# A change to a kernel

A Trainium2 kernel in Tile for eight cores. Each change is traced through the code before it is run; then its result is given, and at the end why.

## The kernel

This version passes the check below. Parts that the changes do not touch are left out, as marked.

~~~python
import contextlib
import concourse.bass as bass
import concourse.tile as tile
from concourse import mybir
from concourse.masks import make_identity
from concourse.kernels.custom_comms.mesh import tile_mesh_allgather_device
BF = mybir.dt.bfloat16
HF = mybir.dt.float16
F32 = mybir.dt.float32
ALU = mybir.AluOpType
ACT = mybir.ActivationFunctionType
AX = mybir.AxisListType
GROUPS = [list(range(8))]
BIG = 3.0e38
NH = 2
TH = 2
HT = 256
NB = 4
def input_shard_spec():
    ax = ("core_a", "core_b", "hbm")
    return {"x": (ax, None, None), "ctx_1024": (ax, None, None)}
def kernel(tc, ins, outs):
    nc = tc.nc
    ins = {k: v[tuple(slice(None) for _ in v.shape)] for k, v in ins.items()}
    out = outs[0][:, :, :]
    with contextlib.ExitStack() as st:
        cst = st.enter_context(tc.sbuf_pool(name="cst", bufs=1))
        wk = st.enter_context(tc.sbuf_pool(name="wk", bufs=2))
        pbig = st.enter_context(tc.psum_pool(name="pbig", bufs=5))
        psm = st.enter_context(tc.psum_pool(name="psm", bufs=1))
        pya = st.enter_context(tc.psum_pool(name="pya", bufs=2))
        def big():
            return pbig.tile([128, 512], F32, name="big", tag="big")
# ... lines 34 to 37 left out
        def yacc():
            y = pya.tile([128, 512], F32, name="yacc", tag="yacc")
            return y[:, 0:HT].rearrange("p (t d) -> p t d", d=128)
        def yt():
            return pya.tile([128, 1024], HF, name="yt", tag="yacc")
        def c(shape, dt, name):
            return cst.tile(shape, dt, name=name, tag=name)
        def w(shape, dt, name, bufs=None):
            return wk.tile(shape, dt, name=name, tag=name, bufs=bufs)
        V, S, G, PE, SP = nc.vector, nc.scalar, nc.gpsimd, nc.tensor, nc.sync
        man = contextlib.ExitStack()
        man.enter_context(tc.manual_schedule(engines=None))
        ctx_s = c([128, NH, TH, 128], BF, "ctx_s")
        SP.dma_start(out=ctx_s[:], in_=ins["ctx_1024"].rearrange("b s d -> (b s) d").rearrange("(h p t) d -> p h t d", h=NH, t=TH))
        x_s = c([128, NH, TH, 128], BF, "x_s")
        SP.dma_start(out=x_s[:], in_=ins["x"].rearrange("b s d -> (b s) d").rearrange("(h p t) d -> p h t d", h=NH, t=TH))
        wg_s = c([128, 8], BF, "wg_s")
        S.dma_start(out=wg_s[:], in_=ins["L0_xattn_Wg"])
        brow = c([1, 4, 128], BF, "brow")
        S.dma_start(out=brow[0:1, 0, 0:8], in_=ins["L0_xattn_bg"].unsqueeze(0))
        w1 = c([128, 8, 512], BF, "w1")
        w1p = c([128, 8, 512], HF, "w1p")
        for g in range(4):
            SP.dma_start(out=w1[:, 2 * g:2 * g + 2, :], in_=ins["L0_xattn_W1"][2 * g:2 * g + 2].rearrange("e d f -> d e f"))
        G.dma_start(out=w1p[127:128, :, :], in_=ins["L0_xattn_b1"].unsqueeze(0))
        kx = c([128, NH * NB, 2, 2, 64], HF, "kx")
        vb = c([128, 32, 3, 2, 8], HF, "vb")
        oneb = c([128, 3, 2, 8], HF, "oneb")
        selc = c([128, 2, 2], F32, "selc")
        msc = c([128, 4], F32, "msc")
        wke = c([128, 2, 4, 2, 16], BF, "wke")
        wqe = c([128, 2, 4, 2, 16], BF, "wqe")
        bke = c([1, 2, 4, 2, 16], BF, "bke")
        bqe = c([1, 2, 4, 2, 16], BF, "bqe")
        nmx = [c([128, 2, 4, 32], HF, "nmx%d" % h) for h in range(NH)]
        onesl = c([1, 512], BF, "onesl")
        onesrow = c([1, 128], BF, "onesrow")
        dummy = c([128, 2], F32, "dummy")
        V.memset(dummy[:], 0.0)
        warm = c([128, 512], HF, "warm")
        V.memset(warm[:].bitcast(F32), 0.0)
        V.memset(onesrow[:], 1.0)
        V.memset(onesl[:], 1.0)
        V.memset(bke[:], 0.0)
        V.memset(bqe[:], 0.0)
        S.activation(out=dummy[:, 1:2], in_=dummy[:, 0:1], func=ACT.Exp)
# ... lines 84 to 86 left out
        G.affine_select(out=tm[:], in_=ident[:], compare_op=ALU.not_equal, fill=-1.0, base=-127, pattern=[[0, 128]], channel_multiplier=1)
        identh = c([128, 128], HF, "identh")
        make_identity(nc, identh[:])
        mhalf = c([128, TH], F32, "mhalf")
        V.memset(mhalf[:], -0.5)
        m8b = c([128, NH * TH, 8], F32, "m8b")
        V.memset(m8b[:], BIG)
        g8b = [c([128, TH, 8], F32, "g8b%d" % h) for h in range(NH)]
        for h in range(NH):
# ... lines 96 to 99 left out
        S.dma_start(out=g_s[:, 0:2], in_=ins["g_xattn"].partition_broadcast(128))
        S.dma_start(out=g_s[:, 2:4], in_=ins["g_ffn"].partition_broadcast(128))
        w2 = c([128, 32, 128], BF, "w2")
        w2v = ins["L0_xattn_W2"].rearrange("e f d -> (e f) d").rearrange("(p c) d -> p c d", c=32)
        SP.dma_start(out=w2[:, 0:8, :], in_=w2v[:, 0:8, :])
        SP.dma_start(out=w2[:, 8:32, :], in_=w2v[:, 8:32, :])
        SP.dma_start(out=b2r[0:128:16, :], in_=ins["L0_xattn_b2"])
        gw_s = c([32, 128], BF, "gw_s")
        SP.dma_start(out=gw_s[:], in_=ins["L0_ffn_gate_w"])
        gb_s = c([128, 32], BF, "gb_s")
        SP.dma_start(out=gb_s[:], in_=ins["L0_ffn_gate_bias"].partition_broadcast(128))
        wgn = c([128, 17, 128], BF, "wgn")
        wun = c([128, 17, 128], BF, "wun")
        wdn = c([128, 2048], BF, "wdn")
        wdsn = c([128, 128], BF, "wdsn")
        SP.dma_start(out=wgn[:, 0:16, :], in_=ins["L0_ffn_w_gate"].rearrange("e i d -> (e i) d").rearrange("(p c) d -> p c d", c=16))
        SP.dma_start(out=wun[:, 0:16, :], in_=ins["L0_ffn_w_up"].rearrange("e i d -> (e i) d").rearrange("(p c) d -> p c d", c=16))
# ... lines 117 to 122 stand in the diff
            SP.dma_start(out=wqkvo[:, i, :], in_=ins["L1_xattn_" + n])
        cols = c([128, 8], BF, "cols")
        SP.dma_start(out=brow[0:1, 3, :], in_=ins["L1_xattn_b_V"].unsqueeze(0))
        for be, n in ((bke, "b_K"), (bqe, "b_Q")):
# ... lines 127 to 136 stand in the diff
            dt = srcs[0].dtype
            idt = ident if dt == BF else identh
            p = (get or sm)(dt)
            pv = p[:].rearrange("p (n m) -> p n m", m=128)
            k, m = srcs[0].shape
            for i, s in enumerate(srcs):
                PE.transpose(out=pv[0:m, i, 0:k], in_=s, identity=idt[0:k, 0:k])
            evac(dst, pv[0:m, 0:len(srcs), 0:k])
        ev_dve = lambda o, i: V.tensor_copy(out=o, in_=i)
        ev_act = lambda o, i: S.copy(out=o, in_=i)
        NT = NH * TH
        wps = pya.tile([128, 512], F32, name="wps", tag="yacc")
# ... lines 149 to 164 stand in the diff
            xh = w([128, TH, 128], HF, "xh")
            for t in range(TH):
                V.tensor_scalar(out=xh[:, t, :], in0=src[:, t, :], scalar1=mv[:, t, 0:1], scalar2=rs[:, t:t + 1], op0=ALU.subtract, op1=ALU.mult)
            if one:
                V.memset(xh[:, :, 127:128], 1.0)
            return xh
        def tpose(srcs, get=None):
            dt = srcs[0].dtype
            idt = ident if dt == BF else identh
            p = (get or sm)(dt)
            pv = p[:].rearrange("p (n m) -> p n m", m=128)
            k, m = srcs[0].shape
            for i, s_ in enumerate(srcs):
                PE.transpose(out=pv[0:m, i, 0:k], in_=s_, identity=idt[0:k, 0:k])
            return pv[0:m, 0:len(srcs), 0:k]
        def ln_T(xh, get=None):
            return tpose([xh[:, t, :] for t in range(TH)], get)
        def ln_ev(ps, nm, ev):
            xT = w([128, TH, 128], HF, "xT" + nm)
            ev(xT[:], ps)
            return xT[:].rearrange("p t m -> p (t m)")
        ctxT = c([128, NH, TH, 128], BF, "ctxT")
        cps = tpose([ctx_s[:, h, t, :] for h in range(NH) for t in range(TH)])
        ev_act(ctxT[:].rearrange("p h t m -> p (h t) m"), cps)
        keep_warm(3)
        st1 = [ln_stats(x_s[:, h, :, :]) for h in range(NH)]
        lgp = sm()
        lgv = lgp[:, 0:NT * 8].rearrange("p (t e) -> p t e", e=8)
        for t in range(NT):
            PE.matmul(out=lgv[:, t, :], lhsT=ctxT[:, t // TH, t % TH, :], rhs=wg_s[:], start=True, stop=False)
            PE.matmul(out=lgv[:, t, :], lhsT=onesrow[:], rhs=brow[0:1, 0, 0:8], start=False, stop=True)
        xh1 = [None, None]
        xh1[0] = ln_norm(x_s[:, 0, :, :], st1[0], True)
        def fold(e):
            p = big()
            PE.matmul(out=p[:], lhsT=tm[:], rhs=w1[:, e, :], start=True, stop=True)
            ev_act(w1p[0:127, e, :], p[0:127, :])
        lg = c([128, NT, 8], F32, "lg")
        V.tensor_copy(out=lg[:], in_=lgv)
# ... lines 204 to 208 left out
        V.tensor_tensor(out=ex[:], in0=lg[:], in1=m8[:, :, 0:1].broadcast_to([128, NT, 8]), op=ALU.subtract)
        V.tensor_copy(out=m8b[:, :, 0:2], in_=m8[:, :, 0:2])
        fold(1)
        S.activation(out=ex[:], in_=ex[:], func=ACT.Exp)
        xT1 = [None, None]
        p = ln_T(xh1[0])
        xh1[1] = ln_norm(x_s[:, 1, :, :], st1[1], True)
# ... lines 216 to 218 left out
        xT1[0] = ln_ev(p, "1", ev_dve)
# ... lines 220 to 222 left out
        V.tensor_tensor(out=msk[:], in0=lg[:], in1=lgr[:], op=ALU.not_equal)
        p = ln_T(xh1[1])
        V.tensor_tensor(out=msk[:], in0=msk[:], in1=ex[:], op=ALU.mult)
        fold(4)
        s1 = c([128, NT], F32, "s1")
        V.tensor_reduce(out=s1[:], in_=msk[:], axis=AX.X, op=ALU.add)
        V.reciprocal(out=s1[:], in_=s1[:])
        xT1[1] = ln_ev(p, "1", ev_dve)
        V.tensor_tensor(out=msk[:], in0=msk[:], in1=s1[:].unsqueeze(2).broadcast_to([128, NT, 8]), op=ALU.mult)
        c1r = c([128, NT, 8, 16], HF, "c1r")
        V.tensor_copy(out=c1r[:].rearrange("p t e r -> p (t e) r"), in_=msk[:].rearrange("p t e -> p (t e)").unsqueeze(2).broadcast_to([128, NT * 8, 16]))
        fold(5)
        fold(6)
        cb1 = c([128, NT, 128], HF, "cb1")
        p = tpose([c1r[:, t, :, :].rearrange("p e r -> p (e r)") for t in range(NT)])
        ev_dve(cb1[:], p)
        fold(7)
        keep_warm(1)
        tg = c([128, 4], F32, "tg")
        G.memset(wke[:], 0.0)
        G.memset(wqe[:], 0.0)
        for h in range(NH):
            G.memset(nmx[h][:], 0.0)
        sv_ = selc[:].rearrange("p e h -> p (e h)")
        G.tensor_tensor(out=sv_, in0=ident[:, 16:20], in1=ident[:, 52:56], op=ALU.add)
        G.tensor_tensor(out=sv_, in0=sv_, in1=ident[:, 88:92], op=ALU.add)
        G.tensor_tensor(out=sv_, in0=sv_, in1=ident[:, 124:128], op=ALU.add)
        G.memset(vb[:].rearrange("p a e h d -> p (a e h d)").bitcast(F32), 0.0)
        G.memset(oneb[:], 0.0)
        G.memset(oneb[0:64, 0:3:2, 0, :], 1.0)
# ... lines 253 to 259 stand in the diff
            def second():
                q, hs = pend.pop(0)
                for f in range(2):
                    for t in range(TH):
# ... lines 264 to 269 stand in the diff
                for f in range(2):
                    PE.matmul(out=hv[:, f, :], lhsT=w1f[:, 2 * q + f::32], rhs=xT1[h], start=True, stop=True)
# ... lines 272 to 299 stand in the diff
        wuT = c([128, 17, 128], BF, "wuT")
        wdT = c([128, 17, 128], BF, "wdT")
        def prep2():
            S.activation(out=tg[:], in_=g_s[:], func=ACT.Tanh)
            ev_act(gwT[:].unsqueeze(1), tpose([gw_s[:]], bigt))
            yield
            k = 0
            for wn, wT, g0, g1 in ((wgn, wgT, 0, 8), (wun, wuT, 0, 8), (wgn, wgT, 8, 16), (wun, wuT, 8, 16),
                                   (wdn, wdT, 0, 8), (wdn, wdT, 8, 16), (wgn, wgT, 16, 17), (wun, wuT, 16, 17), (wdn, wdT, 16, 17)):
                if wn is wdn:
                    src = [wdsn[:]] if g0 == 16 else [wdn[:, i::16] for i in range(g0, g1)]
                else:
                    src = [wn[:, i, :] for i in range(g0, g1)]
                p = tpose(src, bigt)
                yield
                (ev_dve if k in (0, 2) else ev_act)(wT[:, g0:g1, :], p)
                k += 1
                yield
        def gate2(h, out):
            xv = x1[:, h, :, :]
            st_ = ln_stats(xv)
# ... lines 321 to 326 stand in the diff
            yield
            xT = ln_ev(p, "2", ev_dve)
            yield
            lp = sm()
            lv = lp[:, 0:TH * 32].rearrange("p (t e) -> p t e", e=32)
            for t in range(TH):
                PE.matmul(out=lv[:, t, :], lhsT=xT[:, t * 128:(t + 1) * 128], rhs=gwT[:], start=True, stop=True)
            out.append(xT)
            yield
            sc = w([128, TH, 32], F32, "sc")
# ... lines 337 to 342 stand in the diff
            sv = sb[:].rearrange("p t (g a b) -> p (t g) a b", a=2, b=2)
            NG = TH * 8
# ... lines 345 to 371 stand in the diff
            yield
            e8 = w([128, TH, 8], F32, "e8")
# ... lines 374 to 400 stand in the diff
            fin = []
            def second():
                oi, c0, n, aw = pend.pop(0)
                for k in range(n):
                    for t in range(TH):
                        PE.matmul(out=yv[:, t, :], lhsT=aw[:, k, t * 128:(t + 1) * 128], rhs=wdT[:, c0 + k, :],
                                  start=(oi == 0 and k == 0 and t == 0), stop=(oi == 8), skip_group_check=True)
            def finish():
                a, b, d = fin.pop(0)
                V.tensor_tensor(out=a[:], in0=b[:], in1=d[:], op=ALU.mult)
            for oi, (c0, c1_) in enumerate(order):
                n = c1_ - c0
                guv = [big()[:].rearrange("p (k t) -> p k t", k=2) for _ in range(2)]
# ... lines 414 to 445 stand in the diff
                G.tensor_copy(out=cdup[:, h * NB:(h + 1) * NB, :, t, :],
                              in_=ctxT[:, h, t, :].rearrange("p (b j) -> p b j", j=32).unsqueeze(2).broadcast_to([128, NB, 2, 32]))
        def prep3a():
            for wt, i in ((wke, 0), (wqe, 2)):
# ... lines 450 to 465 stand in the diff
                PE.matmul(out=vp[:], lhsT=onesrow[:], rhs=brow[0:1, 3, :].unsqueeze(1).broadcast_to([1, 4, 128]), start=True, stop=False, skip_group_check=True)
                for b in range(4):
                    bb = b4 * 4 + b
                    PE.matmul(out=vp[:, b * 128:(b + 1) * 128], lhsT=cdup[:, bb].rearrange("p a t j -> p (a t j)"), rhs=wqkvo[:, 1, :],
                              start=False, stop=(b == 3), skip_group_check=True)
                vv = vp[:].rearrange("p (bj e h d) -> p bj e h d", bj=16, e=2, h=2)
                yield
                for hh in range(2):
                    S.copy(out=vb[64 * hh:64 * hh + 64, b4 * 16:(b4 + 1) * 16, 0:3:2, hh, :], in_=vv[64 * hh:64 * hh + 64, :, :, hh, :])
                yield
# ... lines 476 to 498 stand in the diff
            for e in range(2):
                for b in range(NB):
                    for g in range(4):
# ... lines 502 to 511 stand in the diff
                for bp in range(2):
                    PE.matmul(out=qpv[:, e, bp * 128:(bp + 1) * 128], lhsT=nmx[h][:, bp].rearrange("p g x -> p (g x)"), rhs=identh[:],
# ... lines 514 to 560 stand in the diff
            ones_f = c([128, 128], F32, "ones_f")
            G.memset(ones_f[:], 1.0 / 65536.0)
            asum = c([128, 2], F32, "asum")
            for i, src in enumerate((f1n, f2n)):
                ab = w([128, 512], BF, "ab")
                S.activation(out=ab[:], in_=src[:], func=ACT.Abs, accum_out=asum[:, i:i + 1])
                yield
            scp = big()
            PE.matmul(out=scp[:, 0:2], lhsT=ones_f[:], rhs=asum[:], start=True, stop=True)
            yield
            thr = c([128, 4], F32, "thr")
            V.tensor_scalar(out=thr[:, 0:2], in0=scp[:, 0:2], scalar1=1e-8, scalar2=0.5, op0=ALU.max, op1=ALU.mult)
            V.tensor_scalar(out=thr[:, 2:4], in0=scp[:, 0:2], scalar1=1e-8, scalar2=-0.5, op0=ALU.max, op1=ALU.mult)
            fts = []
            for i, src in enumerate((f1n, f2n)):
                neg = w([128, 512], BF, "neg")
                V.tensor_scalar(out=neg[:], in0=src[:], scalar1=thr[:, 2 + i:3 + i], scalar2=None, op0=ALU.is_lt)
                ft = w([128, 512], BF, "ft")
                V.tensor_scalar(out=ft[:], in0=src[:], scalar1=thr[:, i:i + 1], scalar2=None, op0=ALU.is_gt)
                G.tensor_tensor(out=ft[:], in0=ft[:], in1=neg[:], op=ALU.subtract)
                fts.append(ft)
                yield
            yield
            yield
            for i, (ft, dst) in enumerate(((fts[0], f1T), (fts[1], f2T))):
                p = tpose([ft[:, k * 128:(k + 1) * 128] for k in range(4)] if i == 0 else [ft[:, k::4] for k in range(4)], bigt)
                yield
                ev_act(dst[:], p)
        mine = [c([128, TH, 128], BF, "mine%d" % h) for h in range(NH)]
        every = [c([128, 8, TH * 128], BF, "every%d" % h) for h in range(NH)]
        of = out.rearrange("b s d -> (b s) d").rearrange("(r h p t) d -> h r p t d", r=8, h=NH, t=TH)
        def ffn(h):
            xv = x3[:, h, :, :]
            st_ = ln_stats(xv)
            yield
            yield
            xh = ln_norm(xv, st_)
            yield
            p = ln_T(xh)
            yield
            xT = ln_ev(p, "4", ev_dve)
            yield
            gh = w([128, 4, HT], HF, "gh")
            for f in range(4):
                hp = big()
                PE.matmul(out=hp[:, 0:HT], lhsT=f1T[:, f, :], rhs=xT, start=True, stop=True)
                S.activation(out=gh[:, f, :], in_=hp[:, 0:HT], func=ACT.Gelu, bias=cols[:, 4 + f:5 + f])
            ov = yacc()
            for t in range(TH):
                PE.matmul(out=ov[:, t, :], lhsT=onesrow[:], rhs=brow[0:1, 2, :], start=(t == 0), stop=False, skip_group_check=True)
            for f in range(4):
                for t in range(TH):
                    PE.matmul(out=ov[:, t, :], lhsT=gh[:, f, t * 128:(t + 1) * 128], rhs=f2T[:, f, :], start=False, stop=(f == 3), skip_group_check=True)
            yield
            V.scalar_tensor_tensor(out=mine[h][:], in0=ov, scalar=tg[:, 3:4], in1=x3[:, h, :, :], op0=ALU.mult, op1=ALU.add)
        def send(h):
            tile_mesh_allgather_device(tc, every[h][:], mine[h][:].rearrange("p t d -> p (t d)"), "R p f -> S p R f", replica_groups=GROUPS)
            for r in range(8):
                (nc.sync if r % 2 else nc.scalar).dma_start(out=of[h, r], in_=every[h][:, r, :].rearrange("p (t d) -> p t d", t=TH))
        def step(g, n=1):
            for _ in range(n):
                if next(g, "end") == "end":
                    return False
            return True
        def chain(*gs):
            for g in gs:
                yield from g
        def run(*gs):
            for g in gs:
                while step(g):
# ... lines 631 to 667 stand in the diff
~~~

## The check

Each version is built for the chip and then run in the instruction-level simulator with its race detector on. The run must end, and the outputs must be finite and agree with the reference within bounds. A version can fail by a data race, a semaphore race, a deadlock, NaN or inf, wrong values, a read of memory that it has not written, or a refusal by the build. The simulator fills memory that was never written with NaN and refuses most reads of bytes that still belong to an earlier tile. Tile gives a tile its slot at its first write; tiles of one tag take their slots in the order in which the code first writes them, while other ready work may be reordered; a deadlock over slots is found when the kernel is built.

## Change 1, to the kernel above

~~~diff
--- before.py
+++ after.py
@@ -117,6 +117,10 @@
         SP.dma_start(out=wgn[:, 16, :], in_=ins["L0_ffn_sh_gate"])
         SP.dma_start(out=wun[:, 16, :], in_=ins["L0_ffn_sh_up"])
         SP.dma_start(out=wdsn[:], in_=ins["L0_ffn_sh_down"])
+        f1n = c([128, 512], BF, "f1n")
+        SP.dma_start(out=f1n[:], in_=ins["L1_ffn_W1"].rearrange("(p c) d -> p (c d)", c=4))
+        f2n = c([128, 512], BF, "f2n")
+        SP.dma_start(out=f2n[:], in_=ins["L1_ffn_W2"])
         SP.dma_start(out=wdn[:].rearrange("p (e i) -> p e i", i=64), in_=ins["L0_ffn_w_down"].rearrange("e h i -> h e i"))
         wqkvo = c([128, 4, 128], BF, "wqkvo")
         for i, n in enumerate(("W_K", "W_V", "W_Q", "W_O")):
@@ -127,10 +131,6 @@
             for e in range(2):
                 SP.dma_start(out=be[0:1, e, :, 0, :], in_=ins["L1_xattn_" + n].rearrange("(g e c) -> e g c", g=4, e=2)[e].unsqueeze(0))
         SP.dma_start(out=cols[:, 4:8], in_=ins["L1_ffn_b1"].rearrange("(p c) -> p c", c=4))
-        f1n = c([128, 512], BF, "f1n")
-        SP.dma_start(out=f1n[:], in_=ins["L1_ffn_W1"].rearrange("(p c) d -> p (c d)", c=4))
-        f2n = c([128, 512], BF, "f2n")
-        SP.dma_start(out=f2n[:], in_=ins["L1_ffn_W2"])
         SP.dma_start(out=brow[0:1, 1, :], in_=ins["L1_xattn_b_O"].unsqueeze(0))
         SP.dma_start(out=brow[0:1, 2, :], in_=ins["L1_ffn_b2"].unsqueeze(0))
         def transposes(dst, srcs, evac, get=None):
@@ -149,16 +149,21 @@
         def keep_warm(n):
             for _ in range(n):
                 PE.matmul(out=wps[:], lhsT=warm[:, 0:128], rhs=warm[:], start=True, stop=True)
-        def ln_stats(src):
-            stt = w([128, TH, 6], F32, "bnst")
-            mv = w([128, TH, 2], F32, "bnmv")
-            rs = w([128, TH], F32, "bnrs")
-            for t in range(TH):
-                V.bn_stats(out=stt[:, t, :], in_=src[:, t, :])
+        stp = [c([128, TH, 9], F32, "stp%d" % i) for i in range(4)]
+        for q_ in stp:
+            V.memset(q_[:], 0.0)
+            V.memset(q_[:, :, 8:9], 128.0 * 1e-5)
+        lnk = [0]
+        def ln_stats(src, pieces=False):
+            stt = stp[lnk[0] % 4]
+            lnk[0] += 1
+            mv = w([128, TH, 2], F32, "bnmv", 3)
+            rs = w([128, TH], F32, "bnrs", 3)
+            for t in range(TH):
+                V.bn_stats(out=stt[:, t, 0:6], in_=src[:, t, :])
             for t in range(TH):
                 V.bn_aggr(out=mv[:, t, :], in_=stt[:, t, :])
-            G.tensor_scalar(out=rs[:], in0=mv[:, :, 1], scalar1=1e-5, scalar2=None, op0=ALU.add)
-            G.tensor_tensor(out=rs[:], in0=rs[:], in1=mhalf[:], op=ALU.pow)
+            G.tensor_tensor(out=rs[:], in0=mv[:, :, 1], in1=mhalf[:], op=ALU.pow)
             return mv, rs
         def ln_norm(src, st_, one=False):
             mv, rs = st_
@@ -253,7 +258,7 @@
         G.memset(oneb[64:128, 0:3:2, 1, :], 1.0)
         w1f = w1p[:].rearrange("p e f -> p (e f)")
         x1 = c([128, NH, TH, 128], F32, "x1")
-        def moe1(h):
+        def moe1(h, plan):
             yv = yacc()
             cb = cb1[:, h * TH:(h + 1) * TH, :].rearrange("p t m -> p (t m)").unsqueeze(1).broadcast_to([128, 2, HT])
             pend = []
@@ -264,6 +269,9 @@
                         PE.matmul(out=yv[:, t, :], lhsT=hs[:, f, t * 128:(t + 1) * 128], rhs=w2[:, 2 * q + f, :], start=False,
                                   stop=(q == 15 and f == 1), skip_group_check=True)
             fin = []
+            def finish():
+                a, b = fin.pop(0)
+                V.tensor_tensor(out=a[:], in0=b[:], in1=cb, op=ALU.mult)
             for q in range(16):
                 hp = big()
                 hv = hp[:].rearrange("p (f t) -> p f t", f=2)
@@ -272,28 +280,32 @@
                 if q == 1:
                     for t in range(TH):
                         PE.matmul(out=yv[:, t, :], lhsT=cb1[:, h * TH + t, :], rhs=b2r[:], start=(t == 0), stop=False, skip_group_check=True)
-                hs = w([128, 2, HT], HF, "hs", 6)
-                if q % 5 in (0, 2):
+                hs = w([128, 2, HT], HF, "hs", 7)
+                old = len(fin)
+                if plan[q] == "D":
                     V.scalar_tensor_tensor(out=hs[:], in0=hv, scalar=0.0, in1=cb, op0=ALU.max, op1=ALU.mult)
                 else:
-                    hr = w([128, 2, HT], HF, "hr", 5)
+                    hr = w([128, 2, HT], HF, "hr", 6)
                     S.activation(out=hr[:], in_=hv, func=ACT.Relu)
-                    fin.append((hs, hr))
-                if fin and (len(fin) > 1 or q % 5 in (0, 2)):
-                    a, b = fin.pop(0)
-                    V.tensor_tensor(out=a[:], in0=b[:], in1=cb, op=ALU.mult)
+                    if plan[q] == "P":
+                        G.tensor_tensor(out=hs[:], in0=hr[:], in1=cb, op=ALU.mult)
+                    else:
+                        fin.append((hs, hr))
+                yield
+                if old:
+                    finish()
                 pend.append((q, hs))
-                if len(pend) > 3:
+                if len(pend) > 4:
                     second()
                 yield
             while fin:
-                a, b = fin.pop(0)
-                V.tensor_tensor(out=a[:], in0=b[:], in1=cb, op=ALU.mult)
+                finish()
             while len(pend) > 1:
                 second()
-            yield
+                yield
             second()
-            V.scalar_tensor_tensor(out=x1[:, h, :, :], in0=yv, scalar=tg[:, 0:1], in1=x_s[:, h, :, :], op0=ALU.mult, op1=ALU.add)
+            for t in range(TH):
+                V.scalar_tensor_tensor(out=x1[:, h, t, :], in0=yv[:, t, :], scalar=tg[:, 0:1], in1=x_s[:, h, t, :], op0=ALU.mult, op1=ALU.add)
         x2 = c([128, NH, TH, 128], F32, "x2")
         gwT = c([128, 32], BF, "gwT")
         wgT = c([128, 17, 128], BF, "wgT")
@@ -321,6 +333,7 @@
             yield
             yield
             yield
+            yield
             xh = ln_norm(xv, st_)
             yield
             p = ln_T(xh)
@@ -337,6 +350,7 @@
             S.activation(out=sc[:], in_=lv, func=ACT.Tanh, scale=0.5)
             yield
             V.tensor_scalar(out=sc[:], in0=sc[:], scalar1=0.5, scalar2=0.5, op0=ALU.mult, op1=ALU.add)
+            yield
             sb = w([128, TH, 32], F32, "sb")
             V.tensor_tensor(out=sb[:], in0=sc[:], in1=gb_s[:].unsqueeze(1).broadcast_to([128, TH, 32]), op=ALU.add)
             yield
@@ -345,27 +359,35 @@
             mx = w([128, NG, 2], F32, "mx")
             mn = w([128, NG, 2], F32, "mn")
             V.tensor_tensor(out=mx[:], in0=sv[:, :, :, 0], in1=sv[:, :, :, 1], op=ALU.max)
+            yield
             V.tensor_tensor(out=mn[:], in0=sv[:, :, :, 0], in1=sv[:, :, :, 1], op=ALU.min)
+            yield
             t1 = w([128, NG], F32, "t1")
             t2 = w([128, NG], F32, "t2")
             t3 = w([128, NG], F32, "t3")
             gs = w([128, TH, 8], F32, "gs")
             V.tensor_tensor(out=t1[:], in0=mx[:, :, 0], in1=mx[:, :, 1], op=ALU.max)
+            yield
             V.tensor_tensor(out=t2[:], in0=mx[:, :, 0], in1=mx[:, :, 1], op=ALU.min)
+            yield
             V.tensor_tensor(out=t3[:], in0=mn[:, :, 0], in1=mn[:, :, 1], op=ALU.max)
             yield
             V.tensor_tensor(out=t2[:], in0=t2[:], in1=t3[:], op=ALU.max)
+            yield
             V.tensor_tensor(out=gs[:].rearrange("p t g -> p (t g)"), in0=t1[:], in1=t2[:], op=ALU.add)
+            yield
             g8 = w([128, TH, 8], F32, "g8")
             gr = w([128, TH, 8], F32, "gr")
             for t in range(TH):
                 V.max(out=g8[:, t, :], in_=gs[:, t, :])
-            yield
+                yield
             V.tensor_copy(out=g8b[h][:, :, 0:4], in_=g8[:, :, 0:4])
+            yield
             for t in range(TH):
                 V.match_replace(out=gr[:, t, :], in_to_replace=g8b[h][:, t, :], in_values=gs[:, t, :], imm_value=-BIG)
-            yield
+                yield
             V.tensor_tensor(out=gr[:], in0=gr[:], in1=gs[:], op=ALU.not_equal)
+            yield
             mk = w([128, TH, 32], F32, "mk")
             V.tensor_tensor(out=mk[:].rearrange("p t (g a) -> p (t g) a", a=4), in0=sb[:].rearrange("p t (g a) -> p (t g) a", a=4),
                             in1=gr[:].rearrange("p t g -> p (t g)").unsqueeze(2).broadcast_to([128, NG, 4]), op=ALU.mult)
@@ -374,27 +396,33 @@
             er = w([128, TH, 32], F32, "er")
             for t in range(TH):
                 V.max(out=e8[:, t, :], in_=mk[:, t, :])
+                yield
             for t in range(TH):
                 V.match_replace(out=er[:, t, :], in_to_replace=e8[:, t, :], in_values=mk[:, t, :], imm_value=-BIG)
-            yield
+                yield
             V.tensor_tensor(out=er[:], in0=er[:], in1=mk[:], op=ALU.not_equal)
+            yield
             V.tensor_tensor(out=er[:], in0=er[:], in1=sc[:], op=ALU.mult)
             yield
             s2 = w([128, TH], F32, "s2")
             V.tensor_reduce(out=s2[:], in_=er[:], axis=AX.X, op=ALU.add)
+            yield
             V.tensor_scalar(out=s2[:], in0=s2[:], scalar1=1e-20, scalar2=0.4, op0=ALU.add, op1=ALU.mult)
+            yield
             V.reciprocal(out=s2[:], in_=s2[:])
             yield
             V.tensor_tensor(out=er[:], in0=er[:], in1=s2[:].unsqueeze(2).broadcast_to([128, TH, 32]), op=ALU.mult)
+            yield
             c2r = w([128, TH, 32, 4], HF, "c2r")
             V.tensor_copy(out=c2r[:].rearrange("p t e r -> p (t e) r"), in_=er[:].rearrange("p t e -> p (t e)").unsqueeze(2).broadcast_to([128, TH * 32, 4]))
             yield
             p = tpose([c2r[:, t, :, :].rearrange("p e r -> p (e r)") for t in range(TH)])
+            yield
             yield
             cb2 = w([128, TH, 128], HF, "cb2")
             ev_dve(cb2[:], p)
             out.append(cb2[:].rearrange("p t m -> p (t m)").unsqueeze(1).broadcast_to([128, 2, HT]))
-        def moe2(h, xT, cb2, pool):
+        def moe2(h, xT, cb2, plan, last=None):
             yv = yacc()
             order = [(16, 17)] + [(i, i + 2) for i in range(0, 16, 2)]
             pend = []
@@ -414,32 +442,40 @@
                 for i, wT in enumerate((wgT, wuT)):
                     for k in range(n):
                         PE.matmul(out=guv[i][:, k, :], lhsT=wT[:, c0 + k, :], rhs=xT, start=True, stop=True)
-                sg = w([128, 2, HT], HF, "sg", 5)
+                sg = w([128, 2, HT], HF, "sg", 6)
                 S.activation(out=sg[:, 0:n, :], in_=guv[0][:, 0:n, :], func=ACT.Silu)
-                aw = w([128, 2, HT], HF, "aw", 5)
+                if oi == 8 and last is not None:
+                    last()
+                aw = w([128, 2, HT], HF, "aw", 6)
                 if c0 == 16:
+                    yield
                     V.tensor_tensor(out=aw[:, 0:n, :], in0=guv[1][:, 0:n, :], in1=sg[:, 0:n, :], op=ALU.mult)
+                    yield
                 else:
-                    av = w([128, 2, HT], HF, "av", 5)
-                    if oi % 2 == 0:
+                    av = w([128, 2, HT], HF, "av", 6)
+                    how = plan[oi - 1]
+                    if how != "D":
                         uh = w([128, 2, HT], HF, "uh", 4)
                         S.copy(out=uh[:], in_=guv[1])
-                        (G if oi in pool else V).tensor_tensor(out=av[:], in0=uh[:], in1=cb2, op=ALU.mult)
-                    else:
-                        V.tensor_tensor(out=av[:], in0=guv[1], in1=cb2, op=ALU.mult)
+                    yield
+                    if len(fin) > 1:
+                        finish()
+                        yield
+                    (G if how == "P" else V).tensor_tensor(out=av[:], in0=(guv[1] if how == "D" else uh[:]), in1=cb2, op=ALU.mult)
                     fin.append((aw, av, sg))
-                if len(fin) > 1:
-                    finish()
+                    yield
                 pend.append((oi, c0, n, aw))
-                if len(pend) > 2:
+                if len(pend) > 3:
                     second()
                 yield
             while fin:
                 finish()
+                yield
+            while len(pend) > 1:
+                second()
             second()
-            yield
-            second()
-            V.scalar_tensor_tensor(out=x2[:, h, :, :], in0=yv, scalar=tg[:, 2:3], in1=x1[:, h, :, :], op0=ALU.mult, op1=ALU.add)
+            for t in range(TH):
+                V.scalar_tensor_tensor(out=x2[:, h, t, :], in0=yv[:, t, :], scalar=tg[:, 2:3], in1=x1[:, h, t, :], op0=ALU.mult, op1=ALU.add)
         cdup = c([128, 8, 2, TH, 32], BF, "cdup")
         for h in range(NH):
             for t in range(TH):
@@ -450,16 +486,17 @@
                 G.tensor_copy(out=wt[:, :, :, 0, :], in_=wqkvo[:, i, :].rearrange("p (g e c) -> p e g c", g=4, e=2))
             V.tensor_reduce(out=msc[:], in_=ident[:].rearrange("p (g x d) -> p x g d", x=4, d=8), axis=AX.XY, op=ALU.add)
         def prep3():
+            cb_ = ctxT[:].rearrange("p h t (b j) -> p h b t j", b=NB)
             for e in range(2):
                 kp = big()
-                PE.matmul(out=kp[:], lhsT=wke[:, e].rearrange("p g z c -> p (g z c)"), rhs=ctxT[:].rearrange("p h t m -> p (h t m)"), start=True, stop=False)
-                PE.matmul(out=kp[:], lhsT=bke[0:1, e].rearrange("p g z c -> p (g z c)"), rhs=onesl[:], start=False, stop=True)
-                kv = kp[:].rearrange("p (h t b j) -> p h b t j", h=NH, t=TH, b=NB)
+                for h in range(NH):
+                    PE.matmul(out=kp[:, h * HT:(h + 1) * HT], lhsT=wke[:, e].rearrange("p g z c -> p (g z c)"), rhs=cb_[:, h], start=(h == 0), stop=False, skip_group_check=True)
+                PE.matmul(out=kp[:], lhsT=bke[0:1, e].rearrange("p g z c -> p (g z c)"), rhs=onesl[:], start=False, stop=True, skip_group_check=True)
+                yield
                 yield
                 for i in range(2):
-                    for h in range(NH):
-                        S.activation(out=kx[:, h * NB:(h + 1) * NB, e, i, :].rearrange("p b (t j) -> p b t j", t=TH), in_=kv[:, h],
-                                     func=ACT.Identity, scale=msc[:, i:i + 1], bias=selc[:, e, i:i + 1])
+                    S.activation(out=kx[:, :, e, i, :], in_=kp[:].rearrange("p (b k) -> p b k", k=64), func=ACT.Identity, scale=msc[:, i:i + 1], bias=selc[:, e, i:i + 1])
+                    yield
                     yield
             for b4 in range(2):
                 vp = big()
@@ -476,23 +513,26 @@
         x3 = c([128, NH, TH, 128], F32, "x3")
         def attn_q(h, out):
             xv = x2[:, h, :, :]
-            st_ = ln_stats(xv)
-            yield
-            yield
-            xh = ln_norm(xv, st_)
-            yield
-            p = ln_T(xh)
-            yield
-            xT = ln_ev(p, "3", ev_dve)
-            yield
             qps = pya.tile([128, 512], F32, name="yacc", tag="yacc")
             qpv = qps[:].rearrange("p (e m) -> p e m", e=2)
+            for e in range(2):
+                PE.matmul(out=qpv[:, e, :], lhsT=bqe[0:1, e].rearrange("p g z c -> p (g z c)"), rhs=onesl[:, 0:HT], start=(e == 0), stop=False, skip_group_check=True)
+            st_ = ln_stats(xv)
+            yield
+            yield
+            xh = ln_norm(xv, st_)
+            yield
+            p = ln_T(xh)
+            yield
+            xT = ln_ev(p, "3", ev_dve)
+            yield
             xb = xT.rearrange("p (t b j) -> p b t j", t=TH, b=NB)
             for e in range(2):
-                PE.matmul(out=qpv[:, e, :], lhsT=wqe[:, e].rearrange("p g z c -> p (g z c)"), rhs=xb, start=(e == 0), stop=False, skip_group_check=True)
-                PE.matmul(out=qpv[:, e, :], lhsT=bqe[0:1, e].rearrange("p g z c -> p (g z c)"), rhs=onesl[:, 0:HT], start=False, stop=True, skip_group_check=True)
+                PE.matmul(out=qpv[:, e, :], lhsT=wqe[:, e].rearrange("p g z c -> p (g z c)"), rhs=xb, start=False, stop=True, skip_group_check=True)
+            yield
             q0 = w([128, 2, NB, 64], HF, "q0")
-            S.copy(out=q0[:].rearrange("p e b q -> p (e b q)"), in_=qps[:])
+            S.copy(out=q0[:, 0].rearrange("p b q -> p (b q)"), in_=qpv[:, 0])
+            V.tensor_copy(out=q0[:, 1].rearrange("p b q -> p (b q)"), in_=qpv[:, 1])
             yield
             nm = w([128, 2, 4, 4], HF, "nm")
             sps = [big() for g in range(4)]
@@ -502,10 +542,10 @@
                         PE.matmul(out=sps[g][64 * (b % 2):64 * (b % 2) + 64, (2 * (b // 2) + e) * 128:(2 * (b // 2) + e + 1) * 128],
                                   lhsT=q0[32 * g:32 * g + 32, e, b, :], rhs=kx[32 * g:32 * g + 32, h * NB + b, e].rearrange("p i k -> p (i k)"),
                                   start=True, stop=True, skip_group_check=True, tile_position=(32 * g, 64 * (b % 2)))
+            yield
             for g in range(4):
                 V.tensor_reduce(out=nm[:, :, g, :], in_=sps[g][:].rearrange("p (a x k) -> p a x k", a=2, k=64), axis=AX.X, op=ALU.max, negate=True)
-                if g % 2:
-                    yield
+                yield
             V.tensor_copy(out=nmx[h][:, :, :, 16:32], in_=nm[:].rearrange("p a g x -> p a (g x)").unsqueeze(2).broadcast_to([128, 2, 4, 16]))
             yield
             for e in range(2):
@@ -514,47 +554,55 @@
                               start=False, stop=True, skip_group_check=True)
             yield
             qx = w([128, 2, NB, 64], HF, "qx")
-            S.copy(out=qx[:].rearrange("p e b q -> p (e b q)"), in_=qps[:])
+            S.copy(out=qx[:, 0].rearrange("p b q -> p (b q)"), in_=qpv[:, 0])
+            (V.tensor_copy if h == 0 else S.copy)(out=qx[:, 1].rearrange("p b q -> p (b q)"), in_=qpv[:, 1])
             out.append(qx)
+            yield
         def attn_s(h, qx):
             sps = [big() for g in range(4)]
-            for e in range(2):
-                for b in range(NB):
-                    for g in range(4):
-                        PE.matmul(out=sps[g][:, (e * NB + b) * 64:(e * NB + b + 1) * 64], lhsT=kx[32 * g:32 * g + 32, h * NB + b, e].rearrange("p i k -> p (i k)"),
-                                  rhs=qx[32 * g:32 * g + 32, e, b, :], start=True, stop=True, skip_group_check=True, tile_position=(32 * g, 0))
-            pts = []
-            for g in range(4):
-                pT = w([128, 2, NB, 64], HF, "pT", 5)
-                S.activation(out=pT[:].rearrange("p e b q -> p (e b q)"), in_=sps[g][:], func=ACT.Exp, scale=float(8.0 ** -0.5))
-                pts.append(pT)
-                if g % 2:
-                    yield
-            cs = pya.tile([128, 512], F32, name="yacc", tag="yacc")
-            cv = cs[:].rearrange("p (s b q) -> p s b q", s=2, b=NB)
-            for e in range(2):
-                for g in range(4):
-                    PE.matmul(out=cs[32 * g:32 * g + 32, HT:2 * HT], lhsT=oneb[:, e:e + 2].rearrange("p e h d -> p (e h d)"),
-                              rhs=pts[g][:, e].rearrange("p b q -> p (b q)"), start=(e == 0), stop=(e == 1), skip_group_check=True, tile_position=(0, 32 * g))
+            spv = [p[:].rearrange("p (a e b q) -> p a e b q", a=2, e=2, b=2) for p in sps]
             for b in range(NB):
                 for e in range(2):
                     for g in range(4):
-                        PE.matmul(out=cv[32 * g:32 * g + 32, 0, b, :], lhsT=vb[:, (h * NB + b) * 4 + g, e:e + 2].rearrange("p e h d -> p (e h d)"),
-                                  rhs=pts[g][:, e, b, :], start=False, stop=(e == 1), skip_group_check=True, tile_position=(0, 32 * g))
-            yield
+                        PE.matmul(out=spv[g][:, b // 2, e, b % 2, :], lhsT=kx[32 * g:32 * g + 32, h * NB + b, e].rearrange("p i k -> p (i k)"),
+                                  rhs=qx[32 * g:32 * g + 32, e, b, :], start=True, stop=True, skip_group_check=True, tile_position=(32 * g, 0))
+            yield
+            cs = pya.tile([128, 512], F32, name="yacc", tag="yacc")
+            cv = cs[:].rearrange("p (s b q) -> p s b q", s=2, b=NB)
+            cT = w([128, TH, NB, 32], HF, "cT")
             rc = w([128, HT], F32, "rc")
-            V.reciprocal(out=rc[:], in_=cs[:, HT:2 * HT])
-            cT = w([128, TH, NB, 32], HF, "cT")
-            V.tensor_tensor(out=cT[:].rearrange("p t b j -> p b t j"), in0=cv[:, 0].rearrange("p b (t j) -> p b t j", t=TH),
-                            in1=rc[:].rearrange("p (b t j) -> p b t j", b=NB, t=TH), op=ALU.mult)
-            yield
+            pts = [[], []]
+            for a in range(2):
+                for g in range(4):
+                    pT = w([128, 2, 2, 64], HF, "pT", 16)
+                    S.activation(out=pT[:], in_=spv[g][:, a], func=ACT.Exp, scale=float(8.0 ** -0.5))
+                    pts[a].append(pT)
+            yield
+            for a in range(2):
+                for e in range(2):
+                    for g in range(4):
+                        PE.matmul(out=cs[32 * g:32 * g + 32, HT + 128 * a:HT + 128 * (a + 1)], lhsT=oneb[:, e:e + 2].rearrange("p e h d -> p (e h d)"),
+                                  rhs=pts[a][g][:, e].rearrange("p b q -> p (b q)"), start=(a == 0 and e == 0), stop=(e == 1), skip_group_check=True, tile_position=(0, 32 * g))
+                for b in range(2):
+                    for e in range(2):
+                        for g in range(4):
+                            PE.matmul(out=cv[32 * g:32 * g + 32, 0, 2 * a + b, :], lhsT=vb[:, (h * NB + 2 * a + b) * 4 + g, e:e + 2].rearrange("p e h d -> p (e h d)"),
+                                      rhs=pts[a][g][:, e, b, :], start=False, stop=(e == 1), skip_group_check=True, tile_position=(0, 32 * g))
+                yield
+            for a in range(2):
+                V.reciprocal(out=rc[:, 128 * a:128 * (a + 1)], in_=cs[:, HT + 128 * a:HT + 128 * (a + 1)])
+                V.tensor_tensor(out=cT[:, :, 2 * a:2 * a + 2, :].rearrange("p t b j -> p b t j"), in0=cv[:, 0, 2 * a:2 * a + 2, :].rearrange("p b (t j) -> p b t j", t=TH),
+                                in1=rc[:, 128 * a:128 * (a + 1)].rearrange("p (b t j) -> p b t j", b=2, t=TH), op=ALU.mult)
+                yield
             ov = sm()
             o2 = ov[:, 0:HT].rearrange("p (t d) -> p t d", t=TH)
             for t in range(TH):
                 PE.matmul(out=o2[:, t, :], lhsT=onesrow[:], rhs=brow[0:1, 1, :], start=True, stop=False, skip_group_check=True)
                 PE.matmul(out=o2[:, t, :], lhsT=cT[:, t].rearrange("p b j -> p (b j)"), rhs=wqkvo[:, 3, :], start=False, stop=True, skip_group_check=True)
             yield
-            V.scalar_tensor_tensor(out=x3[:, h, :, :], in0=o2, scalar=tg[:, 1:2], in1=x2[:, h, :, :], op0=ALU.mult, op1=ALU.add)
+            for t in range(TH):
+                V.scalar_tensor_tensor(out=x3[:, h, t, :], in0=o2[:, t, :], scalar=tg[:, 1:2], in1=x2[:, h, t, :], op0=ALU.mult, op1=ALU.add)
+            yield
         f1T = c([128, 4, 128], BF, "f1T")
         f2T = c([128, 4, 128], BF, "f2T")
         def prep4():
@@ -631,37 +679,63 @@
                     pass
         def weave(main, *sides):
             q = 0
+            due = [0.0] * len(sides)
             while step(main):
-                for g, q0_, n in sides:
+                for i, (g, q0_, n) in enumerate(sides):
                     if q >= q0_:
-                        step(g, n)
+                        due[i] += n
+                        while due[i] >= 1:
+                            step(g)
+                            due[i] -= 1
                 q += 1
-        ax = chain(prep2(), prep3())
         def late(n, f):
             for _ in range(n):
                 yield
             f()
-        weave(moe1(0), (ax, 3, 1), (late(9, prep3a), 0, 1))
+        ax = chain(prep2(), prep4(), prep3())
+        weave(moe1(0, "DAPDAPADPADAPADA"), (ax, 5, 0.5), (late(20, prep3a), 0, 1))
         ga, gb = [], []
         g0 = gate2(0, ga)
-        weave(moe1(1), (g0, 0, 1), (ax, 0, 1))
-        run(ax, g0)
-        ax = prep4()
+        weave(moe1(1, "DAPDAPADPADAPADA"), (g0, 0, 1), (ax, 0, 0.7))
+        run(g0, ax)
         g1 = gate2(1, gb)
-        weave(moe2(0, *ga, pool=(2, 4, 6)), (g1, 0, 2), (ax, 2, 1))
+        weave(moe2(0, *ga, plan="PPAPPAPP"), (g1, 0, 1.5))
         run(g1)
         qa, qb = [], []
         a0 = attn_q(0, qa)
-        weave(moe2(1, *gb, pool=(2, 4, 6)), (a0, 0, 1), (ax, 0, 1))
-        run(a0, ax)
+        def table(func):
+            S.activation(out=dummy[:, 1:2], in_=dummy[:, 0:1], func=func)
+        weave(moe2(1, *gb, plan="PAPAPAPA", last=lambda: table(ACT.Exp)), (a0, 0, 0.6))
+        run(a0)
         a1 = attn_q(1, qb)
+        s0 = attn_s(0, *qa)
+        f0 = ffn(0)
+        step(a1)
+        step(s0, 2)
+        step(a1, 5)
+        step(s0, 2)
+        step(a1, 1)
+        step(a1, 1)
+        step(a1, 5)
         step(a1, 2)
-        weave(attn_s(0, *qa), (a1, 0, 1))
-        f0 = ffn(0)
-        weave(a1, (f0, 0, 1))
-        weave(attn_s(1, *qb), (f0, 0, 1))
+        s1_ = attn_s(1, *qb)
+        step(s1_, 2)
+        step(s0, 2)
+        step(s0, 2)
+        step(s1_, 1)
+        step(f0, 1)
+        step(s1_, 1)
+        step(f0, 2)
+        step(s1_, 1)
+        step(f0, 1)
+        step(s1_, 1)
+        step(f0, 1)
+        step(s1_, 2)
+        step(f0, 1)
+        f1 = ffn(1)
+        step(f1, 1)
         run(f0)
-        run(ffn(1))
+        run(f1)
         man.close()
         send(0)
         send(1)
~~~

### Trace

1. The diff in order.
   - The f1n and f2n DMAs move ahead of wdn.
   - `ln_stats`: four constant tiles `stp0..3` of [128,2,9] replace bnst; `bn_aggr` reads 9 columns; the add of eps is gone; bnmv/bnrs have 3 slots.
   - moe1: a per-q plan, `hs` 7 slots, `hr` 6, `pend` up to 4, more yields, x1 written per t.
   - gate2: yields only.
   - moe2: a plan, `sg`/`aw`/`av` 6 slots, a delayed finish, a table call on `dummy`.
   - prep3: kp in (h b t j) column order.
   - attn_q: qps seeded with the bias first; q0 and qx copied in halves by S and V (qx of h=1 by S alone).
   - attn_s: split into halves `a`, `pT` of [128,2,2,64] with 16 slots.
   - The driver: fractional `due` counts and a hand-written step order.

2. LayerNorm statistics. Does column 6..8 hold something undefined? `V.memset(q_[:], 0.0)` fills all 18 floats, then `q_[:, :, 8:9]` becomes 128e-5. `bn_stats` rewrites 0:6 only. As triples of (count, mean, count·variance), the third is (0, 0, 128·1e-5). It adds nothing to count 128 or the mean, and adds 1e-5 to the variance after division by 128. That equals the removed add. The Trainium skill does not say what the triple's layout is; six columns for the two halves of a row is consistent with it. There are eight calls on four tiles, and each `bn_aggr` directly follows its `bn_stats`, so reuse overwrites nothing still needed. The pow on G takes SBUF operands.

3. moe1 trips, with plan "DAPDAPADPADAPADA" (16 letters). q=0 is D: V writes hs0. q=1 is A: fin=[1], old=0. q=2 is P: old=1, G writes hs2, and after the yield finish writes hs1. So hs2 takes its slot before hs1. `second()` for q runs at q+4, when five are pending, and a finish comes at q+1, so every hs is written before PE reads it. At most about six are unreleased against seven slots. At q=15 (A) the tail `while fin` finishes it, then four remaining seconds run. The yv seed with `start=(t == 0)` at q==1 precedes the first second (q=4). This closes.

4. moe2 trips. oi=0 writes aw0 directly. oi=1 and 2 fill fin. oi=3 finishes 1, then second(0). oi=4 finishes 2, then second(1). At oi=8 finish(6) and second(5) run, and fin=[7,8], pend=[6,7,8] drain afterwards. Each aw k is written at k+2 and read at k+3. Plans have eight letters, indexed oi-1 = 0..7; `uh` exists whenever `how` is not D, and no D occurs.

5. Order of producers. Are wke, f1T and gwT written before use? The main of moe1(0) has 35 yields; `late(20, prep3a)` fires on its 21st step, within that range. ax starts at q=5 at 0.5, about 15 steps, still in prep2 (19 yields), so prep3 comes later than prep3a. The tg activation is in ax's first step, before x1. `run(g0, ax)` finishes wgT, wuT, wdT, kx and vb before moe2.

6. Does prep3's layout still fit kx? Column h·256 + b·64 + t·32 + j viewed as (b k), k=64, gives row h·4+b, matching `kx[:, h*NB+b, e, i]`. Flags: h=0 starts and clears the bank's bits; h=1 without start finds clear bits and overwrites; bke adds over all 512. The Trainium skill's PSUM page describes this overwrite-where-clear behaviour.

7. qps. The bqe matmul at e=0 starts, e=1 overwrites clear bits, wqe adds later with start=False, then the nmx matmul adds. No other start hits that bank. S reads half 0 and V half 1 of one bank: a collision if simultaneous. Both are accesses to one tile, so the framework's same-bank dependency serializes two engines within a tensor.

8. Can `big` (five slots) deadlock in moe2(1) woven with attn_q(0), whose sps take four? Main steps: oi0–2 take three each, oi3 onward four. oi4 begins at q=13, oi5 at q=17. a0 advances 0.6: its eighth step (sps) falls after q=13, when oi4's two tiles have their S readers issued. The first reduce falls after q=14 (or 15 by rounding), the second after q=16. At q=17 guv needs two: one free plus two released is three. The third and fourth reduces follow by q=20, before oi6 at q=21. No allocation needs a later instruction.

9. The hand order. a1 step 1; s0 steps 1–2 (four bigs, read by the exps at once); a1 2–6; s0 3–4; a1 7, 8 (four bigs, free by then), 9–13, 14–15, and step 15 appends qx before `attn_s(1, *qb)`. Then s1_ 1–2, s0 5–8 complete x3[:,0] before f0 step 1. s1_ 7–8 complete x3[:,1] before f1 step 1. The single `sm` slot: f0 step 4 transposes, step 5 evacuates, and only s1_ step 6 (V only) lies between; s1_ step 7 then takes it.

10. Tag yacc (two slots), in write order: qps0, yv of moe2(1), qps1, cs0, cs1, ov0, ov1. qps0 is released at a0 step 15 and yv at x2, so qps1 and cs0 fit. cs1 at s1_ step 3 takes qps1's slot, released at a1 step 15. ov0 takes cs0's after s0 step 6.

11. attn_s flags. `start=(a == 0 and e == 0)` clears bank and quadrant once per g; the vb columns and the a=1 denominators meet clear bits at e=0 and add at e=1. A start at a=1 would have dropped partial sums, and the code does not issue one. sps columns (a e b q) match pT (e b q). `rc` and `cT` halves are all written before the ov matmul. Slot growth is about 8 KiB, far from the limit by the visible tiles.

12. Weighing. No step found a fault. The riskiest new access is the four-bank sps hold inside moe2(1), closed by the reduces issued after q=14 and q=16. The remaining doubt is `bn_aggr` over a zero-count triple, and the arithmetic supports it. The forecast is that the version passes.

Verdict before the run: it passes the check (chance of passing: 85 in 100).

### Result

The version passed the check.

## Why change 1 passed

A near version deadlocked:

~~~text
concourse.bass_interp.DeadlockException: Deadlock detected!
Tile big_1458 (needed by I-1462, InstMatmult from kernel.py::542) is waiting for a slot of tag 'big' (without tag= or offset=, a tile's tag is its name) of pool 'pbig' (bufs=5); all of that tag's slots are held by big_1361, big_1362, big_1363, big_1364, big_1457.
If the tiles on a line above must be live at the same time, raise bufs= for their tag or give some of them another tag.
Core 0, ins I-1463, InstMatmult from kernel.py::542 deadlocked waiting for instruction I-1462, InstMatmult from kernel.py::542 to start in instruction I-1463
[cut]
~~~

From that version to this one:

~~~diff
--- before.py
+++ after.py
@@ -556,5 +556,5 @@
             qx = w([128, 2, NB, 64], HF, "qx")
             S.copy(out=qx[:, 0].rearrange("p b q -> p (b q)"), in_=qpv[:, 0])
-            V.tensor_copy(out=qx[:, 1].rearrange("p b q -> p (b q)"), in_=qpv[:, 1])
+            (V.tensor_copy if h == 0 else S.copy)(out=qx[:, 1].rearrange("p b q -> p (b q)"), in_=qpv[:, 1])
             out.append(qx)
             yield
@@ -572,24 +572,24 @@
             cT = w([128, TH, NB, 32], HF, "cT")
             rc = w([128, HT], F32, "rc")
-            first = True
+            pts = [[], []]
             for a in range(2):
-                pts = []
                 for g in range(4):
-                    pT = w([128, 2, 2, 64], HF, "pT", 9)
+                    pT = w([128, 2, 2, 64], HF, "pT", 16)
                     S.activation(out=pT[:], in_=spv[g][:, a], func=ACT.Exp, scale=float(8.0 ** -0.5))
-                    pts.append(pT)
-                yield
+                    pts[a].append(pT)
+            yield
+            for a in range(2):
                 for e in range(2):
                     for g in range(4):
                         PE.matmul(out=cs[32 * g:32 * g + 32, HT + 128 * a:HT + 128 * (a + 1)], lhsT=oneb[:, e:e + 2].rearrange("p e h d -> p (e h d)"),
-                                  rhs=pts[g][:, e].rearrange("p b q -> p (b q)"), start=(a == 0 and e == 0), stop=(e == 1), skip_group_check=True, tile_position=(0, 32 * g))
+                                  rhs=pts[a][g][:, e].rearrange("p b q -> p (b q)"), start=(a == 0 and e == 0), stop=(e == 1), skip_group_check=True, tile_position=(0, 32 * g))
                 for b in range(2):
                     for e in range(2):
                         for g in range(4):
                             PE.matmul(out=cv[32 * g:32 * g + 32, 0, 2 * a + b, :], lhsT=vb[:, (h * NB + 2 * a + b) * 4 + g, e:e + 2].rearrange("p e h d -> p (e h d)"),
-                                      rhs=pts[g][:, e, b, :], start=False, stop=(e == 1), skip_group_check=True, tile_position=(0, 32 * g))
-                yield
+                                      rhs=pts[a][g][:, e, b, :], start=False, stop=(e == 1), skip_group_check=True, tile_position=(0, 32 * g))
+                yield
+            for a in range(2):
                 V.reciprocal(out=rc[:, 128 * a:128 * (a + 1)], in_=cs[:, HT + 128 * a:HT + 128 * (a + 1)])
-                yield
                 V.tensor_tensor(out=cT[:, :, 2 * a:2 * a + 2, :].rearrange("p t b j -> p b t j"), in0=cv[:, 0, 2 * a:2 * a + 2, :].rearrange("p b (t j) -> p b t j", t=TH),
                                 in1=rc[:, 128 * a:128 * (a + 1)].rearrange("p (b t j) -> p b t j", b=2, t=TH), op=ALU.mult)
@@ -710,20 +710,31 @@
         a1 = attn_q(1, qb)
         s0 = attn_s(0, *qa)
-        step(s0)
+        f0 = ffn(0)
         step(a1)
-        step(s0)
+        step(s0, 2)
         step(a1, 5)
-        step(s0)
+        step(s0, 2)
         step(a1, 1)
-        step(s0)
         step(a1, 1)
-        run(a1)
+        step(a1, 5)
+        step(a1, 2)
         s1_ = attn_s(1, *qb)
-        step(s1_)
-        f0 = ffn(0)
-        weave(s0, (s1_, 0, 1))
-        weave(s1_, (f0, 0, 1))
+        step(s1_, 2)
+        step(s0, 2)
+        step(s0, 2)
+        step(s1_, 1)
+        step(f0, 1)
+        step(s1_, 1)
+        step(f0, 2)
+        step(s1_, 1)
+        step(f0, 1)
+        step(s1_, 1)
+        step(f0, 1)
+        step(s1_, 2)
+        step(f0, 1)
+        f1 = ffn(1)
+        step(f1, 1)
         run(f0)
-        run(ffn(1))
+        run(f1)
         man.close()
         send(0)
~~~

`big` has five slots, and `attn_s` and `attn_q` each take four at once with `sps = [big() for g in range(4)]`. The most fragile place is therefore a1's score matmuls, its step 8, while s0's scores are still unread.

In this version both `a` rounds of `S.activation(out=pT[:], ...)` stand before one yield. `step(s0, 2)` issues all eight, and they are s0's only readers of `sps`. ScalarE reaches them before any copy of a1, so four slots come free before a1 needs them. The eight `pT` tiles of one head are now live together; the near version's nine slots would have held them, and 16 hold those of both heads.

The near version issued only the `a=0` exps before a1's step 8. The `a=1` exps came after `run(a1)`. In that order a1's `S.copy(out=qx[:, 0]...` stands ahead of them on ScalarE. That copy needs a1's `nmx` matmul, which stands on PE behind the stalled score matmuls: a cycle.

The message fits: by the hunk header `+542,10`, line 542 is the score matmul of `attn_q`, and the four consecutive names big_1361 to big_1364 are one `sps` list, s0's; big_1457 is a1's first, and big_1458 the one refused. The five slots come from the message and `bufs=5`; that a slot is freed only after its tile's last access is Tile's release rule. The queue order comes from the code under `manual_schedule`. Tile finds this deadlock while building, so no program reaches a chip.

The trace in hindsight. The forecast was right. Step 9 decided it: "four bigs, read by the exps at once" and "four bigs, free by then" are exactly what the near version lacked. It asserts the point in a few words, without following the ScalarE order behind it. Step 12 ranks the `sps` hold inside moe2(1) as riskiest, whereas the near version broke in the hand-written order.

One sentence of step 11 is false: a start at a=1, e=0 would not have dropped partial sums. By then every a=0 sum in that bank and quadrant is complete, a start clears the bits and not the data, and the a=1 columns have not been written yet. Only a start at e=1 would lose the e=0 part. The code issues neither, so the forecast does not depend on it.

The pass shows, for the simulator, that `bn_aggr` with a zero-count third triple (the doubt in steps 2 and 12) does no harm that the check sees; it does not by itself show that the triple adds the 1e-5. Step 2 rested on a guess at the triple's layout. Step 9's single `sm` slot and the sizes of earlier tiles in step 11 rest partly on left-out lines.

To carry over. When two generators that each take four of five PSUM slots are interleaved by hand, check that every reader of the first one's tiles is issued before the second one's first write, and ahead of any instruction on the same engine that depends on that write.
